# A change to a kernel

A Trainium2 kernel in raw Bass. Each change is traced through the code before it is run; then its result is given, and at the end why.

## The inputs

From the reference program:

~~~python
kernel_name = 'mk_conv_seq_d2_conv_nchw64_1021e3'
~~~

The reference program's inputs, by name, type and shape:

~~~text
x: float32 [16, 64, 64, 64]
L0_conv_conv_w1: float32 [64, 64, 3, 3]
L0_conv_conv_b1: float32 [64]
L0_conv_conv_w2: float32 [64, 64, 3, 3]
L0_conv_conv_b2: float32 [64]
L0_conv_in_proj_w: float32 [64, 256]
L0_conv_conv1d_w: float32 [128, 1, 4]
L0_conv_conv1d_b: float32 [128]
L0_conv_x_proj_w: float32 [128, 36]
L0_conv_dt_proj_w: float32 [4, 128]
L0_conv_dt_proj_b: float32 [128]
L0_conv_A_log: float32 [128, 16]
L0_conv_D: float32 [128]
L0_conv_out_proj_w: float32 [128, 64]
L1_conv_w_cam: float32 [64, 64]
L1_conv_w_q: float32 [32, 64]
L1_conv_w_k: float32 [32, 64]
L1_conv_w_v: float32 [64, 64]
L1_conv_w_bn: float32 [64, 128]
~~~

## The kernel

This version passes the check below. Parts that the changes do not touch are left out, as marked.

~~~python
from contextlib import ExitStack
import concourse.bass as bass
from concourse import mybir
F32 = mybir.dt.float32
BF16 = mybir.dt.bfloat16
ALU = mybir.AluOpType
ACT = mybir.ActivationFunctionType
AX_X = mybir.AxisListType.X
P = 128
IMAGES, CH, HH, WW = 16, 64, 64, 64
L = HH * WW
PAIRS = IMAGES // 2
PAD = HH + 2
D_INNER, D_STATE, D_CONV, DT_RANK = 128, 16, 4, 4
LEAK = 0.01
A_LOG_MAX = 84.0
CHUNK = 512
CHUNKS = L // CHUNK
ROWS = CHUNK // WW
DL = P // D_STATE
GROUPS = D_INNER // DL
BLOCK = 32
BLOCKS = D_INNER // BLOCK
GPB = BLOCK // DL
QDIM = CH // 2
QUARTER = 1024
QUARTERS = L // QUARTER
KT = L // P
NT = QUARTER // P
TICKS = CHUNKS * GROUPS
assert TICKS == QUARTERS * KT
# ... lines 32 to 38 stand in the diff
C_SUM = C_SEL + GPB * P
C_DEN = C_SUM + GPB * BLOCK
C_MASK = C_DEN + P
C_END = C_MASK + 4
def shape_constants():
    import numpy as np
    c = np.zeros((P, C_END), np.float32)
    c[:, C_ID:C_ID + P] = np.eye(P)
    for lane in range(P):
        for g in range(GPB):
            row = DL * g + lane % DL
            for s in range(3):
                c[BLOCK * s + row, C_SEL + P * g + lane] = 1
            c[lane, C_SUM + BLOCK * g + row] = 1
# ... lines 53 to 56 left out
    block = np.arange(P) // 32
    c[:, C_MASK] = -1.0 * (block >= 2)
    c[:, C_MASK + 1] = -1.0 * (block % 2 == 1)
# ... lines 60 to 66 stand in the diff
        span = MAX_TICKS
        if T < 0:
            q, t, span = 0, T + LEAD, LEAD - 4
        if q < QUARTERS and t < span:
            n = NT * CHUNKS
            ev += [("max", q, k) for k in range(n * t // span, n * (t + 1) // span)]
        if q < QUARTERS and t == span + 1:
            ev.append(("turn", q))
        if T == -LEAD:
            ev.insert(0, ("mix",))
        r = T % KT
        if T >= KT:
            done = T // KT - 1
            ev += [("den", done)] if r == 2 else [("res", done)] if r == 4 else []
    if mamba:
        c, r = T // GROUPS + 1, T % GROUPS
        if c < CHUNKS:
            name = {1: "xin", 2: "z", 6: "dt", 7: "B", 8: "C"}.get(r)
            ev += [(name, c)] if name else []
        c = T // GROUPS - 1
        if c >= 0:
# ... lines 88 to 93 stand in the diff
    x1_d = nc.dram_tensor("x1_d", [CH, L], F32, kind="Internal").ap()
    s1q_d = nc.dram_tensor("s1q_d", [P, L], BF16, kind="Internal").ap()
    t2q_d = nc.dram_tensor("t2q_d", [CH, L], BF16, kind="Internal").ap()
    s1k_d = nc.dram_tensor("s1k_d", [P, L], BF16, kind="Internal").ap()
    t2k_d = nc.dram_tensor("t2k_d", [CH, L], BF16, kind="Internal").ap()
    vt_d = nc.dram_tensor("vt_d", [P, KT, CH], F32, kind="Internal").ap()
    with ExitStack() as top:
        banks = [top.enter_context(nc.psum_tensor(f"bank{i}", [P, 512], F32)) for i in range(8)]
        convolutions(nc, banks, x, w1, b1, w2, b2, seq_d)
# ... lines 103 to 109 left out
def convolutions(nc, banks, x, w1, b1, w2, b2, seq_d):
    with ExitStack() as ctx:
        def sb(name, shape, dt=F32):
            return ctx.enter_context(nc.sbuf_tensor(name, shape, dt))
        def sem(name):
            return ctx.enter_context(nc.semaphore(name))
        wbd = [sb("w1bd", [P, 9, P]), sb("w2bd", [P, 9, P])]
        bias = sb("bias", [P, 2])
# ... lines 118 to 142 left out
        def pair(p):
            with nc.Block() as block:
# ... lines 145 to 157 left out
                def _(pe):
                    pe.wait_ge(loaded, 64)
                    for n in range(2 * CHUNKS):
# ... lines 161 to 166 left out
                        for tap in range(9):
                            dy, dx = tap // 3, tap % 3
                            mm = nc.tensor.matmul(
# ... lines 170 to 174 left out
                def _(act):
                    for n in range(2 * CHUNKS):
# ... lines 177 to 180 left out
                        nc.scalar.activation(biased[:, n % 2, :], banks[n % 8][:], ACT.Identity,
                                             bias=bias[:, conv:conv + 1]).then_inc(plus_bias, 1)
                @block.vector
                def _(dve):
                    for n in range(2 * CHUNKS):
# ... lines 186 to 195 left out
                        nc.vector.scalar_tensor_tensor(out=dst, in0=src, scalar=LEAK, in1=src, op0=ALU.mult,
                                                       op1=ALU.max).then_inc(leaky, 1)
            clear(nc, [loaded, summed, plus_bias, leaky, *stored])
        with nc.Fori(0, PAIRS) as p:
            pair(p)
# ... lines 201 to 207 stand in the diff
        def sem(name):
            return ctx.enter_context(nc.semaphore(name))
        cst = sb("cst", [P, C_END])
        selb = sb("selb", [P, GPB, P], BF16)
# ... lines 212 to 215 left out
        wout = sb("wout", [P, CH])
# ... lines 217 to 220 left out
        mixw = sb("mixw", [P, CH])
        small = sb("small", [P, 8 + 2 * GROUPS])
        taps, convb, dtb, dskip = small[:, 0:4], small[:, 4:5], small[:, 5:6], small[:, 6:7]
        alog, amat = small[:, 8:8 + GROUPS], small[:, 8 + GROUPS:8 + 2 * GROUPS]
        ones = sb("ones", [P, 32])
# ... lines 226 to 232 stand in the diff
        bbc = sb("bbc", [P, 2, CHUNK])
        cbc = sb("cbc", [P, 2, CHUNK])
        dtx = sb("dtx", [P, CHUNK])
# ... lines 236 to 241 left out
        stk = sb("stk", [96, 2, 2, BLOCKS, CHUNK])
        dA = sb("dA", [P, 2, CHUNK])
        hst = sb("hst", [P, SRING, CHUNK])
# ... lines 245 to 251 stand in the diff
        rest = sb("rest", [CH, 2, CHUNK])
        mid = sb("mid", [CH, 2, CHUNK], BF16)
        s1st = sb("s1st", [P, 2, CHUNK], BF16)
        t2st = sb("t2st", [CH, 2, CHUNK], BF16)
        xv = sb("xv", [P, 4, 2 * CH])
        energy = sb("energy", [CH, CH])
        s1k = sb("s1k", [P, L], BF16)
        t2k = sb("t2k", [P, L], BF16)
        s1q = sb("s1q", [P, 3, QUARTER], BF16)
        t2q = sb("t2q", [P, 3, QUARTER], BF16)
        vt = sb("vt", [P, KT, CH])
        pr = sb("pr", [P, PRING, 2, CHUNK])
        x1a = sb("x1a", [P, 2, QUARTER])
        mxp = sb("mxp", [P, NT, CHUNKS])
        mx = sb("mx", [P, NT])
        nmx = sb("nmx", [NT, 3, P])
        nm3 = sb("nm3", [NT, 3, P], BF16)
        accs = sb("accs", [P, CHUNK])
        dens = sb("dens", [P, CHUNK])
        rinv = dens
        res = sb("res", [P, CHUNK])
# ... lines 273 to 285 left out
        with nc.Block() as block:
# ... lines 287 to 294 left out
            def _(pool):
                nc.gpsimd.memset(t2k[CH:P, :], 0.0).then_inc(made, 1)
# ... lines 297 to 305 left out
            def _(pe):
                pe.wait_ge(got, 16 * len(loads))
                nc.tensor.matmul(AUX[:, 0:P], wdtt, wdt4, start=True, stop=True).then_inc(wps, 1)
                nc.tensor.matmul(YPS[0:CH, 0:CH], wvt, wbn2, start=True, stop=True).then_inc(wps, 1)
            @block.scalar
            def _(act):
                act.wait_ge(got, 16 * len(loads))
                act.wait_ge(capped, 1)
                nc.scalar.copy(selb[:].rearrange("p g n -> p (g n)"), cst[:, C_SEL:C_SUM])
                nc.scalar.activation(amat, alog, ACT.Exp).then_inc(wdone, 1)
                act.wait_ge(wdone, 1)
                nc.scalar.mul(amat, amat, -1.0)
                act.wait_ge(wps, 2)
                nc.scalar.copy(wdt[:], AUX[:, 0:P])
                nc.scalar.copy(wxv[0:CH, CH:2 * CH], YPS[0:CH, 0:CH])
# ... lines 321 to 341 stand in the diff
                    def load_seq(c):
                        sp.dma_start(seqt[0:CH, c % 2, :], seq_d[bass.ds(i_m, 1)].rearrange("a c l -> (a c) l")
                                     [:, c * CHUNK:(c + 1) * CHUNK]).then_inc(S[f"seq{c % 2}"], 16)
                    def load_q(q):
                        cols = slice(q * QUARTER, (q + 1) * QUARTER)
                        sp.dma_start(s1q[:, q % 3, :], s1q_d[:, cols]).then_inc(S[f"ld_q{q % 3}"], 16)
                        sp.dma_start(t2q[0:CH, q % 3, :], t2q_d[:, cols]).then_inc(S[f"ld_q{q % 3}"], 16)
# ... lines 349 to 354 left out
                    if attn:
                        load_q(0)
                        for k in range(QUARTERS):
                            cols = slice(k * QUARTER, (k + 1) * QUARTER)
                            sp.dma_start(s1k[:, cols], s1k_d[:, cols]).then_inc(S["ld_k"], 16)
                        sp.dma_start(t2k[0:CH, :], t2k_d).then_inc(S["ld_t"], 16)
                        sp.dma_start(vt[:], vt_d).then_inc(S["ld_v"], 16)
# ... lines 362 to 364 left out
                    for T in range(first, last):
                        if mamba:
# ... lines 367 to 385 left out
                            if c >= 0:
                                cols = slice(c * CHUNK, (c + 1) * CHUNK)
                                if r == 4:
                                    if attn and c == 0:
                                        sp.wait_ge(S["ld_x0"], 16)
# ... lines 391 to 394 left out
                                    sp.dma_start(x1_d[:, cols], x1c[0:CH, c % 2, :]).then_inc(S["st_x1"], 16)
                                if r == 9:
                                    if attn:
                                        q = c // 2
                                        sp.wait_ge(S[f"ld_q{q % 3}"], 32 * (q // 3 + 1))
                                        sp.wait_ge(S["ld_k"], 16 * QUARTERS)
                                        sp.wait_ge(S["ld_t"], 16)
                                    sp.wait_ge(S["split"], 4 * (c + 1))
                                    for w, (s1_d, t2_d) in enumerate(((s1q_d, t2q_d), (s1k_d, t2k_d))):
                                        sp.dma_start(s1_d[:, cols], s1st[:, w, :]).then_inc(S["st_split"], 16)
                                        sp.dma_start(t2_d[:, cols], t2st[:, w, :]).then_inc(S["st_split"], 16)
                                if r == 10:
                                    if attn:
                                        sp.wait_ge(S["ld_v"], 16)
                                    copied(sp, ("xv", c))
                                    sp.dma_start(vt_d[:, 4 * c:4 * (c + 1), :], xv[:, :, CH:2 * CH]).then_inc(
                                        S["st_vt"], 16)
# ... lines 412 to 418 stand in the diff
                                if q + 1 < QUARTERS:
                                    load_x1(q + 1)
                                copied(sp, ("res", q - 1))
                                for h in range(2):
                                    a = (q - 1) * QUARTER + h * CHUNK
                                    sp.dma_start(out[bass.ds(i_a, 1)].rearrange("a c l -> (a c) l")
                                                 [:, a:a + CHUNK], res[CH * h:CH * (h + 1), :]).then_inc(
                                        S["st_out"], 16)
                            q, t = (0, T + LEAD - (LEAD - 4)) if T < 0 else (q + 1, t - MAX_TICKS)
                            if q < QUARTERS and t == 2:
                                sp.wait_ge(S["nm3_in"], q + 1)
                                sp.wait_ge(S[f"ld_q{q % 3}"], 32 * (q // 3 + 1))
                                for s in range(3):
                                    sp.dma_start(t2q[CH + s:CH + s + 1, q % 3, :], nm3[:, s, :]).then_inc(
                                        S["nm_row"], 16)
                    if mamba:
                        sp.wait_ge(S["st_x1"], 16 * CHUNKS)
                        sp.wait_ge(S["st_split"], 64 * CHUNKS)
                        sp.wait_ge(S["st_vt"], 16 * CHUNKS)
                    if attn:
# ... lines 439 to 450 stand in the diff
                            if k == 0:
                                pe.wait_ge(S[f"ld_q{q % 3}"], 32 * (q // 3 + 1))
                            if q == 0 and nt == 0 and mc % 2 == 0:
                                pe.wait_ge(S["ld_k"], 16 * QUARTERS)
                            mm = nc.tensor.matmul(A[:], s1q[:, q % 3, nt * P:(nt + 1) * P],
                                                  s1k[:, mc * CHUNK:(mc + 1) * CHUNK], start=True, stop=True)
                        elif kind == "turn":
                            pe.wait_ge(S["max_in"], c + 1)
                            mm = nc.tensor.matmul(A[0:NT, 0:P], mx[:], ident, start=True, stop=True)
                        elif kind == "mix":
                            pe.wait_ge(S["catt_in"], 1)
                            mm = nc.tensor.matmul(A[0:CH, 0:CH], catt[:], wbn1[:], start=True, stop=True)
                        elif kind == "den":
                            pe.wait_ge(S["acc_in"], 2 * (c + 1))
                            mm = nc.tensor.matmul(A[:], cst[:, C_DEN:C_DEN + P], dens[:], start=True, stop=True)
                        elif kind == "res":
                            pe.wait_ge(S[f"ld_x{c % 2}"], 16 * (c // 2 + 1))
                            copied(pe, ("mix",))
                            for h in range(2):
                                mm = nc.tensor.matmul(A[CH * h:CH * (h + 1), :], mixw[:],
                                                      x1a[:, c % 2, h * CHUNK:(h + 1) * CHUNK],
                                                      start=True, stop=True)
                        elif kind in ("xin", "z"):
                            if kind == "xin":
                                pe.wait_ge(S[f"seq{c % 2}"], 16 * (c // 2 + 1))
                            o = 0 if kind == "xin" else D_INNER
                            mm = nc.tensor.matmul(A[:], win[:, o:o + D_INNER], seqt[:, c % 2, :],
                                                  start=True, stop=True)
                        elif kind in ("dt", "B", "C"):
                            pe.wait_ge(S["silu"], 2 * (c + 1))
                            w = {"dt": wdt, "B": wb, "C": wc}[kind]
# ... lines 482 to 488 stand in the diff
                                                  start=True, stop=True)
                        elif kind == "xv":
                            for t in range(4):
                                mm = nc.tensor.matmul(A[:, t * P:(t + 1) * P], x1c[:, c % 2, t * P:(t + 1) * P],
                                                      wxv[:], start=True, stop=True)
                        elif kind == "en":
                            copied(pe, ("xv", c))
# ... lines 496 to 516 stand in the diff
                        if T == 0:
                            pe.wait_ge(S["ld_v"], 16)
                        if t == 0 and q:
                            pe.wait_ge(S["acc_in"], 2 * q)
                        for h in range(2):
                            mm = nc.tensor.matmul(ACC[CH * h:CH * (h + 1), :], vt[:, t, :],
                                                  pr[:, T % PRING, h, :], start=t == 0, stop=t == KT - 1)
                        mm.then_inc(S["pv"], 1)
                    def sums(T):
                        t = T % KT
                        for par in range(2):
                            for h in range(2):
                                o = 64 * par + 32 * h
# ... lines 530 to 580 stand in the diff
                        n[0] += 1
                        ins.then_inc(S["astep"], 1)
                        act.wait_ge(S["astep"], n[0])
                    def event(e):
                        kind, c = e[0], e[-1]
                        if kind == "xin":
                            if c:
                                if c >= 2:
                                    act.wait_ge(S["conv"], c - 1)
                                nc.scalar.copy(xin[:, c % 2, 0:D_CONV - 1],
# ... lines 591 to 625 stand in the diff
                            if c:
# ... lines 627 to 633 stand in the diff
                            nc.scalar.activation(catt[:], energy[:], ACT.Exp, bias=cst1[:, 0:1],
                                                 accum_out=cst1[:, 1:2]).then_inc(S["cexp"], 1)
                        if attn and 0 <= T < TICKS:
# ... lines 637 to 664 stand in the diff
                                link(nc.scalar.activation(em[:], dtx[:], ACT.Abs))
                                nc.scalar.activation(em[:], em[:], ACT.Exp, scale=-1.0).then_inc(S["em_in"], 1)
                                act.wait_ge(S["em1_in"], c + 1)
                                nc.scalar.activation(lnm[:], em1[:], ACT.Ln).then_inc(S["ln_in"], 1)
                            c = T // GROUPS - 1
                            if c >= 0 and r == 7:
                                for w in range(2):
                                    act.wait_ge(S["rest_in"], 2 * c + w + 1)
                                    nc.scalar.copy(mid[:, w, :], rest[:, w, :]).then_inc(S["mid_in"], 1)
                @block.vector
                def _(dve):
                    steps = [0]
                    def link(ins):
                        steps[0] += 1
                        ins.then_inc(S["dstep"], 1)
                        dve.wait_ge(S["dstep"], steps[0])
                    def event(e):
                        kind, c = e[0], e[-1]
# ... lines 683 to 690 stand in the diff
                        elif kind == "turn":
# ... lines 692 to 699 stand in the diff
                            link(nc.vector.tensor_copy(nm3[:, 1, :], nmx[:, 1, :]))
                            nc.vector.tensor_tensor(nm3[:, 2, :], nmx[:, 1, :], nm3[:, 1, :],
# ... lines 702 to 727 stand in the diff
                        if attn and T == first:
                            link(nc.vector.tensor_reduce(cst1[:, 0:1], energy[:], AX_X, ALU.max, negate=True))
                            dve.wait_ge(S["cexp"], 1)
# ... lines 731 to 737 stand in the diff
                            dve.wait_ge(S["pv"], KT * q)
                            if q >= 2:
                                copied(dve, ("res", q - 2))
                            nc.vector.tensor_copy(accs[:], ACC[:]).then_inc(S["acc_in"], 1)
                            dve.wait_ge(S["den"], KT * q // 2)
# ... lines 743 to 770 stand in the diff
                            event(e)
                        if mamba:
                            c = c0 + 1
                            if c < CHUNKS and r == 0 and c == 0:
                                nc.vector.memset(xin[:, 0, 0:D_CONV - 1], 0.0).then_inc(S["xin_in"], 1)
                            if c < CHUNKS and r in (3, 4):
                                x_ = xin[:, c % 2, :]
                                if r == 3:
                                    dve.wait_ge(S["xin_in"], c + 1)
                                    copied(dve, ("xin", c))
                                    if c:
                                        dve.wait_ge(S["silu"], 2 * c)
                                    link(nc.vector.tensor_scalar(cacc[:], x_[:, 0:CHUNK], taps[:, 0:1], convb,
                                                                 ALU.mult, ALU.add))
                                for k in ((1,), (2, 3))[r - 3]:
                                    ins = nc.vector.scalar_tensor_tensor(
# ... lines 787 to 790 left out
                                    else:
                                        ins.then_inc(S["conv"], 1)
# ... lines 793 to 814 left out
                            if c >= 0 and r in (6, 7, 8):
                                for w in range(2):
                                    m1 = cst[:, C_MASK + w:C_MASK + w + 1]
                                    m2 = cst[0:CH, C_MASK + 2 + w:C_MASK + 3 + w]
                                    if r == 6:
                                        dve.wait_ge(S["qk_in"], 2 * c + w + 1)
                                        if c:
                                            dve.wait_ge(S["st_split"], 64 * c)
                                        nc.vector.scalar_tensor_tensor(
                                            out=rest[:, w, :], in0=head[0:CH, w, :], scalar=m2, in1=full[0:CH, w, :],
                                            op0=ALU.mult, op1=ALU.add).then_inc(S["rest_in"], 1)
                                    if r == 7:
                                        nc.vector.scalar_tensor_tensor(
                                            out=s1st[:, w, :], in0=head[:, w, :], scalar=m1, in1=full[:, w, :],
                                            op0=ALU.mult, op1=ALU.add).then_inc(S["split"], 1)
                                    if r == 8:
                                        dve.wait_ge(S["mid_in"], 2 * c + w + 1)
                                        nc.vector.scalar_tensor_tensor(
                                            out=t2st[:, w, :], in0=mid[:, w, :], scalar=m2, in1=rest[:, w, :],
                                            op0=ALU.mult, op1=ALU.add).then_inc(S["split"], 1)
                @block.gpsimd
                def _(pool):
                    if not mamba:
# ... lines 838 to 840 left out
                    for T in range(first, last):
                        c0, r = T // GROUPS, T % GROUPS
                        if 0 <= T < TICKS:
                            if r == 0:
# ... lines 845 to 859 stand in the diff
                            pool.wait_ge(S["du_in"], c + 1)
                            nc.gpsimd.tensor_tensor(usp[:, 1, :], usp[:, 0, :], hi(usp[:, 0, :]),
# ... lines 862 to 865 left out
            clear(nc, list(S.values()))
# ... lines 867 to 908 left out
~~~

## The check

Each version is built for the chip and then run in the instruction-level simulator with its race detector on. The run must end, and the outputs must be finite and agree with the reference within bounds. A version can fail by a data race, a semaphore race, a deadlock, NaN or inf, wrong values, a read of memory that it has not written, or a refusal by the build. The simulator fills memory that was never written with NaN and refuses most reads of bytes that still belong to an earlier tile.

## Change 1, to the kernel above

~~~diff
--- before.py
+++ after.py
@@ -32,7 +32,7 @@
 LEAD, TAIL = GROUPS, 12
 PRING = 4
 SRING = 4
-HRING = 3
+HRING = 6
 MAX_TICKS = KT - 4
 C_ID = 0
 C_SEL = C_ID + P
@@ -60,7 +60,10 @@
     c[:, C_MASK + 2] = -1.0 * (block == 1)
     c[:, C_MASK + 3] = -1.0 * (block == 0)
     return c
-def events_of_tick(T, mamba, attn):
+def group_of(T):
+    k = T % GROUPS
+    return k % BLOCKS * GPB + k // BLOCKS
+def small_uses(T, mamba, attn):
     ev = []
     if attn:
         q, t = T // KT + 1, T % KT
@@ -88,6 +91,26 @@
             name = {3: "out", 4: "q", 5: "k", 9: "xv", 10: "en"}.get(r)
             ev += [(name, c)] if name else []
     return ev
+def plan_of_tick(T, mamba, attn):
+    uses, plan = small_uses(T, mamba, attn), []
+    if attn and 0 <= T < TICKS:
+        plan += [("S", T, 0), ("S", T, 1)]
+    if mamba and 0 <= T + 1 < TICKS:
+        plan.append(("D", T + 1))
+    plan += uses[0:1]
+    if attn and 1 <= T <= TICKS:
+        plan.append(("PV", T - 1))
+    plan += uses[1:2]
+    if mamba and 0 <= T + 1 < TICKS:
+        plan.append(("U", T + 1))
+    if attn and 1 <= T <= TICKS and T % 2 == 0:
+        plan.append(("SUM", T - 1))
+    if mamba and T >= BLOCKS + 1 and (T - BLOCKS - 1) % BLOCKS == 0 and (T - BLOCKS - 1) < TICKS:
+        plan.append(("Y", (T - BLOCKS - 1) // BLOCKS))
+    return plan + uses[2:]
+NOT_RING = ("PV", "U", "SUM", "Y")
+DVE_READS = ("max", "turn", "mix", "den", "res", "en")
+RING = 3
 def build(nc, x, w1, b1, w2, b2, w_in, cw, cb, w_dt_t, w_dt, dt_b, w_b, w_c, a_log, skip, w_out,
           w_cam_t, w_q4, w_k4, w_v, w_bn1_t, w_bn2_t, consts, out):
     seq_d = nc.dram_tensor("seq_d", [IMAGES, CH, L], F32, kind="Internal").ap()
@@ -201,7 +224,8 @@
 def pipeline(nc, banks, seq_d, scratch, w_in, cw, cb, w_dt_t, w_dt, dt_b, w_b, w_c, a_log, skip,
              w_out, w_cam_t, w_q4, w_k4, w_v, w_bn1_t, w_bn2_t, consts, out):
     x1_d, s1q_d, t2q_d, s1k_d, t2k_d, vt_d = scratch
-    SA, SB, ACC, DEN, DPS, UPS, YPS, AUX = banks
+    RB, UB, (ACC, DEN, YPS) = banks[0:RING], banks[RING:RING + 2], banks[RING + 2:]
+    AUX = RB[0]
     with ExitStack() as ctx:
         def sb(name, shape, dt=F32):
             return ctx.enter_context(nc.sbuf_tensor(name, shape, dt))
@@ -226,7 +250,6 @@
         ident = cst[:, C_ID:C_ID + P]
         seqt = sb("seqt", [P, 2, CHUNK])
         xin = sb("xin", [P, 2, CHUNK + D_CONV - 1])
-        zraw = sb("zraw", [P, CHUNK])
         cacc = sb("cacc", [P, CHUNK])
         u = sb("u", [P, 2, CHUNK])
         zs = sb("zs", [P, 2, CHUNK])
@@ -245,7 +268,6 @@
         carry = sb("carry", [P, GROUPS])
         hc = sb("hc", [P, HRING, CHUNK])
         ysb = sb("ysb", [P, CHUNK])
-        y2 = sb("y2", [P, CHUNK])
         x1c = sb("x1c", [P, 2, CHUNK])
         full = sb("full", [P, 2, CHUNK])
         head = sb("head", [P, 2, CHUNK], BF16)
@@ -321,21 +343,33 @@
         clear(nc, [zeroed, got, capped, made, wps, wdone])
         names = """seq0 seq1 xin_in conv silu em_in em1_in ln_in delta_in
                    du_in dres ures stk0 stk1 d_full da_in u_full dbu_in scan carried hc_in y_mm y_in y2_in
-                   st_x1 qk_in rest_in mid_in split st_split st_vt aux_full aux_free
-                   s_full p_full pv den ld_k ld_t ld_v ld_q0 ld_q1 ld_q2 ld_x0 ld_x1 max_in cexp nm3_in
+                   st_x1 qk_in rest_in mid_in split st_split st_vt ring_full act_read dve_read
+                   p_full pv den ld_k ld_t ld_v ld_q0 ld_q1 ld_q2 ld_x0 ld_x1 max_in cexp nm3_in
                    nm_row acc_in st_out catt_in dstep astep gstep""".split()
         S = {n: sem(n) for n in names}
         def image(mamba, attn, i_m, i_a):
             first, last = -LEAD, TICKS + TAIL
-            number, count = {}, 0
+            uses, number, read, reads = [], {}, {}, {"act_read": 0, "dve_read": 0}
             for T in range(first, last):
-                for e in events_of_tick(T, mamba, attn):
-                    number[e] = count
-                    count += 1
+                for e in plan_of_tick(T, mamba, attn):
+                    if e[0] in NOT_RING:
+                        continue
+                    number[e] = len(uses)
+                    uses.append(e)
+                    if e[0] == "S":
+                        read[e] = ("p_full", 2 * e[1] + e[2] + 1)
+                    elif e[0] == "D":
+                        read[e] = ("da_in", e[1] + 1)
+                    else:
+                        sem_of = "dve_read" if e[0] in DVE_READS else "act_read"
+                        reads[sem_of] += 1
+                        read[e] = (sem_of, reads[sem_of])
+            def bank_of(e):
+                return RB[number[e] % RING]
             def full_wait(eng, e):
-                eng.wait_ge(S["aux_full"], number[e] + 1)
+                eng.wait_ge(S["ring_full"], number[e] + 1)
             def copied(eng, e):
-                eng.wait_ge(S["aux_free"], number[e] + 1)
+                eng.wait_ge(S[read[e][0]], read[e][1])
             with nc.Block() as block:
                 @block.sync
                 def _(sp):
@@ -412,7 +446,8 @@
                         if attn:
                             q, t = T // KT, T % KT
                             if T >= 0 and t == 2 and q + 2 < QUARTERS:
-                                sp.wait_ge(S["s_full"], 2 * KT * q)
+                                if q:
+                                    full_wait(sp, ("S", KT * q - 1, 1))
                                 load_q(q + 2)
                             if T >= KT and t == 6:
                                 full_wait(sp, ("res", q - 1))
@@ -439,12 +474,13 @@
                         sp.wait_ge(S["st_out"], 32 * QUARTERS)
                 @block.tensor
                 def _(pe):
+                    def take_bank(e):
+                        if number[e] >= RING:
+                            copied(pe, uses[number[e] - RING])
+                        return bank_of(e)
                     def event(e):
-                        n = number[e]
-                        if n:
-                            pe.wait_ge(S["aux_free"], n)
                         kind, c = e[0], e[-1]
-                        A = AUX
+                        A = take_bank(e)
                         if kind == "max":
                             q, k = e[1], e[2]
                             nt, mc = k // CHUNKS, k % CHUNKS
@@ -482,7 +518,7 @@
                             mm = nc.tensor.matmul(A[:], w[:], u[:, c % 2, :], start=True, stop=True)
                         elif kind == "out":
                             pe.wait_ge(S["y2_in"], c + 1)
-                            mm = nc.tensor.matmul(A[0:CH, :], wout[:], y2[:], start=True, stop=True)
+                            mm = nc.tensor.matmul(A[0:CH, :], wout[:], ysb[:], start=True, stop=True)
                         elif kind in ("q", "k"):
                             copied(pe, ("out", c))
                             mm = nc.tensor.matmul(A[:], (wq if kind == "q" else wk)[:], x1c[:, c % 2, :],
@@ -496,21 +532,20 @@
                             for t in range(4):
                                 mm = nc.tensor.matmul(A[0:CH, 0:CH], xv[:, t, 0:CH], xv[:, t, 0:CH],
                                                       start=t == 0, stop=t == 3)
-                        mm.then_inc(S["aux_full"], 1)
-                    def scores(T):
+                        mm.then_inc(S["ring_full"], 1)
+                    def scores(e):
+                        T, h = e[1:]
                         q, t = T // KT, T % KT
                         if t == 0:
                             pe.wait_ge(S["nm_row"], 48 * (q + 1))
                         if T == 0:
                             pe.wait_ge(S["ld_t"], 16)
-                        for h, bank in enumerate((SA, SB)):
-                            if T >= 1:
-                                pe.wait_ge(S["p_full"], 2 * T - 1 + h)
-                            cols = slice(h * CHUNK, (h + 1) * CHUNK)
-                            nc.tensor.matmul(bank[:], s1k[:, t * P:(t + 1) * P], s1q[:, q % 3, cols],
-                                             start=True, stop=False)
-                            nc.tensor.matmul(bank[:], t2k[:, t * P:(t + 1) * P], t2q[:, q % 3, cols],
-                                             start=False, stop=True).then_inc(S["s_full"], 1)
+                        bank = take_bank(e)
+                        cols = slice(h * CHUNK, (h + 1) * CHUNK)
+                        nc.tensor.matmul(bank[:], s1k[:, t * P:(t + 1) * P], s1q[:, q % 3, cols],
+                                         start=True, stop=False)
+                        nc.tensor.matmul(bank[:], t2k[:, t * P:(t + 1) * P], t2q[:, q % 3, cols],
+                                         start=False, stop=True).then_inc(S["ring_full"], 1)
                     def values(T):
                         q, t = T // KT, T % KT
                         pe.wait_ge(S["p_full"], 2 * T + 2)
@@ -530,51 +565,42 @@
                                 mm = nc.tensor.matmul(DEN[o:o + 32, :], ones[:], pr[:, (T - 1 + par) % PRING, h, :],
                                                       start=t == 1, stop=t == KT - 1, tile_position=(0, o))
                         mm.then_inc(S["den"], 1)
-                    def reduce_states(T):
-                        g = T % GROUPS
-                        if g == 0 and T:
-                            pe.wait_ge(S["y_in"], T // GROUPS)
-                        pe.wait_ge(S["hc_in"], T + 1)
-                        j, gl = g // GPB, g % GPB
-                        nc.tensor.matmul(YPS[BLOCK * j:BLOCK * (j + 1), :],
-                                         cst[:, C_SUM + BLOCK * gl:C_SUM + BLOCK * (gl + 1)], hc[:, T % HRING, :],
-                                         start=gl == 0, stop=gl == GPB - 1,
-                                         tile_position=(0, BLOCK * j)).then_inc(S["y_mm"], 1)
-                    def spread(T):
-                        c, g = T // GROUPS, T % GROUPS
-                        j, gl = g // GPB, g % GPB
-                        if g == 0:
+                    def reduce_states(b):
+                        gl = b % GPB
+                        if gl == 0 and b:
+                            pe.wait_ge(S["y_in"], b // GPB)
+                        pe.wait_ge(S["hc_in"], BLOCKS * (b + 1))
+                        for j in range(BLOCKS):
+                            mm = nc.tensor.matmul(YPS[BLOCK * j:BLOCK * (j + 1), :],
+                                                  cst[:, C_SUM + BLOCK * gl:C_SUM + BLOCK * (gl + 1)],
+                                                  hc[:, (BLOCKS * b + j) % HRING, :],
+                                                  start=gl == 0, stop=gl == GPB - 1, tile_position=(0, BLOCK * j))
+                        mm.then_inc(S["y_mm"], 1)
+                    def spread(T, w, bank):
+                        c, g = T // GROUPS, group_of(T)
+                        if T % GROUPS == 0:
                             pe.wait_ge(S[f"stk{c % 2}"], 16 * 6 * BLOCKS * (c // 2 + 1))
-                        if T:
-                            pe.wait_ge(S["da_in"], T)
-                        nc.tensor.matmul(DPS[:], selb[0:96, gl, :],
-                                         stk[:, c % 2, 0, j, :].bitcast(BF16)[:, 1::2],
-                                         start=True, stop=True).then_inc(S["d_full"], 1)
-                        if T:
-                            pe.wait_ge(S["scan"], T)
-                        nc.tensor.matmul(UPS[:], selb[0:96, gl, :],
-                                         stk[:, c % 2, 1, j, :].bitcast(BF16)[:, 1::2],
-                                         start=True, stop=True).then_inc(S["u_full"], 1)
+                        return nc.tensor.matmul(bank[:], selb[0:96, g % GPB, :],
+                                                stk[:, c % 2, w, g // GPB, :].bitcast(BF16)[:, 1::2],
+                                                start=True, stop=True)
                     for T in range(first, last):
-                        ev = events_of_tick(T, mamba, attn)
-                        if attn and 0 <= T < TICKS:
-                            scores(T)
-                        for e in ev[0:1]:
-                            event(e)
-                        if attn and 1 <= T <= TICKS:
-                            values(T - 1)
-                        for e in ev[1:2]:
-                            event(e)
-                        if attn and 1 <= T <= TICKS and T % 2 == 0:
-                            sums(T - 1)
-                        if mamba and 2 <= T < TICKS + 2:
-                            reduce_states(T - 2)
-                        for e in ev[2:3]:
-                            event(e)
-                        if mamba and 0 <= T + 1 < TICKS:
-                            spread(T + 1)
-                        for e in ev[3:]:
-                            event(e)
+                        for e in plan_of_tick(T, mamba, attn):
+                            if e[0] == "S":
+                                scores(e)
+                            elif e[0] == "D":
+                                spread(e[1], 0, take_bank(e)).then_inc(S["ring_full"], 1)
+                            elif e[0] == "U":
+                                if e[1] >= 2:
+                                    pe.wait_ge(S["scan"], e[1] - 1)
+                                spread(e[1], 1, UB[e[1] % 2]).then_inc(S["u_full"], 1)
+                            elif e[0] == "PV":
+                                values(e[1])
+                            elif e[0] == "SUM":
+                                sums(e[1])
+                            elif e[0] == "Y":
+                                reduce_states(e[1])
+                            else:
+                                event(e)
                 @block.scalar
                 def _(act):
                     def link(ins, n=[0]):
@@ -591,35 +617,37 @@
                                                xin[:, (c - 1) % 2, CHUNK:CHUNK + D_CONV - 1]).then_inc(
                                     S["xin_in"], 1)
                             full_wait(act, e)
-                            nc.scalar.copy(xin[:, c % 2, D_CONV - 1:], AUX[:]).then_inc(S["aux_free"], 1)
+                            nc.scalar.copy(xin[:, c % 2, D_CONV - 1:], bank_of(e)[:]).then_inc(S["act_read"], 1)
                             copied(act, e)
                         elif kind == "z":
+                            if c >= 2:
+                                act.wait_ge(S["y2_in"], c - 1)
                             full_wait(act, e)
-                            nc.scalar.copy(zraw[:], AUX[:]).then_inc(S["aux_free"], 1)
+                            nc.scalar.copy(zs[:, c % 2, :], bank_of(e)[:]).then_inc(S["act_read"], 1)
                             copied(act, e)
                         elif kind == "dt":
                             if c:
                                 act.wait_ge(S["delta_in"], c)
                             full_wait(act, e)
-                            nc.scalar.activation(dtx[:], AUX[:], ACT.Identity, bias=dtb).then_inc(S["aux_free"], 1)
+                            nc.scalar.activation(dtx[:], bank_of(e)[:], ACT.Identity, bias=dtb).then_inc(S["act_read"], 1)
                             copied(act, e)
                         elif kind in ("B", "C"):
                             if c >= 2:
                                 act.wait_ge(S["dbu_in" if kind == "B" else "hc_in"], GROUPS * (c - 1))
                             full_wait(act, e)
-                            nc.scalar.copy((bbc if kind == "B" else cbc)[:, c % 2, :], AUX[:]).then_inc(
-                                S["aux_free"], 1)
+                            nc.scalar.copy((bbc if kind == "B" else cbc)[:, c % 2, :], bank_of(e)[:]).then_inc(
+                                S["act_read"], 1)
                         elif kind == "out":
                             if c:
                                 act.wait_ge(S["st_x1"], 16 * c)
                             full_wait(act, e)
-                            nc.scalar.copy(x1c[0:CH, c % 2, :], AUX[0:CH, :]).then_inc(S["aux_free"], 1)
+                            nc.scalar.copy(x1c[0:CH, c % 2, :], bank_of(e)[0:CH, :]).then_inc(S["act_read"], 1)
                         elif kind in ("q", "k"):
                             w = 0 if kind == "q" else 1
                             if c:
                                 act.wait_ge(S["split"], 4 * c)
                             full_wait(act, e)
-                            nc.scalar.copy(full[:, w, :], AUX[:]).then_inc(S["aux_free"], 1)
+                            nc.scalar.copy(full[:, w, :], bank_of(e)[:]).then_inc(S["act_read"], 1)
                             copied(act, e)
                             nc.scalar.copy(head[:, w, :], full[:, w, :]).then_inc(S["qk_in"], 1)
                         elif kind == "xv":
@@ -627,7 +655,7 @@
                                 copied(act, ("en", c - 1))
                                 act.wait_ge(S["st_vt"], 16 * c)
                             full_wait(act, e)
-                            nc.scalar.copy(xv[:].rearrange("p t n -> p (t n)"), AUX[:]).then_inc(S["aux_free"], 1)
+                            nc.scalar.copy(xv[:].rearrange("p t n -> p (t n)"), bank_of(e)[:]).then_inc(S["act_read"], 1)
                     for T in range(first, last):
                         if attn and T == first:
                             act.wait_ge(S["dstep"], 1)
@@ -637,28 +665,28 @@
                             if T >= PRING:
                                 act.wait_ge(S["pv"], T - PRING + 1)
                                 act.wait_ge(S["den"], (T - PRING) // 2 + 1)
-                            for h, bank in enumerate((SA, SB)):
-                                act.wait_ge(S["s_full"], 2 * T + h + 1)
-                                nc.scalar.activation(pr[:, T % PRING, h, :], bank[:], ACT.Exp).then_inc(
-                                    S["p_full"], 1)
-                        if mamba and 0 <= T < TICKS:
-                            act.wait_ge(S["d_full"], T + 1)
-                            if T >= 2:
-                                act.wait_ge(S["scan"], T - 1)
-                            nc.scalar.activation(dA[:, T % 2, :], DPS[:], ACT.Exp,
-                                                 scale=amat[:, T % GROUPS:T % GROUPS + 1]).then_inc(S["da_in"], 1)
+                            for h in range(2):
+                                full_wait(act, ("S", T, h))
+                                nc.scalar.activation(pr[:, T % PRING, h, :], bank_of(("S", T, h))[:],
+                                                     ACT.Exp).then_inc(S["p_full"], 1)
+                        if mamba and 0 <= T + 1 < TICKS:
+                            full_wait(act, ("D", T + 1))
+                            if T >= 1:
+                                act.wait_ge(S["scan"], T)
+                            g = group_of(T + 1)
+                            nc.scalar.activation(dA[:, (T + 1) % 2, :], bank_of(("D", T + 1))[:], ACT.Exp,
+                                                 scale=amat[:, g:g + 1]).then_inc(S["da_in"], 1)
                         if mamba and 1 <= T <= TICKS:
                             act.wait_ge(S["scan"], T)
-                            nc.scalar.copy(carry[:, (T - 1) % GROUPS:(T - 1) % GROUPS + 1],
+                            g = group_of(T - 1)
+                            nc.scalar.copy(carry[:, g:g + 1],
                                            hst[:, (T - 1) % SRING, CHUNK - 1:CHUNK]).then_inc(S["carried"], 1)
-                        for e in events_of_tick(T, mamba, attn):
+                        for e in small_uses(T, mamba, attn):
                             event(e)
                         if mamba:
                             c, r = T // GROUPS + 1, T % GROUPS
                             if c < CHUNKS and r == 5:
-                                if c >= 2:
-                                    act.wait_ge(S["y2_in"], c - 1)
-                                nc.scalar.activation(zs[:, c % 2, :], zraw[:], ACT.Silu).then_inc(S["silu"], 1)
+                                nc.scalar.activation(zs[:, c % 2, :], zs[:, c % 2, :], ACT.Silu).then_inc(S["silu"], 1)
                                 act.wait_ge(S["conv"], c + 1)
                                 nc.scalar.activation(u[:, c % 2, :], cacc[:], ACT.Silu).then_inc(S["silu"], 1)
                             if c < CHUNKS and r == 8:
@@ -683,8 +711,8 @@
                         if kind == "max":
                             q, k = e[1], e[2]
                             full_wait(dve, e)
-                            nc.vector.reduce_max(mxp[:, k // CHUNKS, k % CHUNKS:k % CHUNKS + 1], AUX[:],
-                                                 AX_X).then_inc(S["aux_free"], 1)
+                            nc.vector.reduce_max(mxp[:, k // CHUNKS, k % CHUNKS:k % CHUNKS + 1], bank_of(e)[:],
+                                                 AX_X).then_inc(S["dve_read"], 1)
                             if k == NT * CHUNKS - 1:
                                 copied(dve, e)
                                 nc.vector.tensor_reduce(mx[:], mxp[:], AX_X, ALU.max).then_inc(S["max_in"], 1)
@@ -692,8 +720,8 @@
                             full_wait(dve, e)
                             if c:
                                 dve.wait_ge(S["nm_row"], 48 * c)
-                            nc.vector.tensor_scalar(nmx[:, 0, :], AUX[0:NT, 0:P], -1.0, None,
-                                                    ALU.mult).then_inc(S["aux_free"], 1)
+                            nc.vector.tensor_scalar(nmx[:, 0, :], bank_of(e)[0:NT, 0:P], -1.0, None,
+                                                    ALU.mult).then_inc(S["dve_read"], 1)
                             copied(dve, e)
                             link(nc.vector.tensor_copy(nm3[:, 0, :], nmx[:, 0, :]))
                             link(nc.vector.tensor_tensor(nmx[:, 1, :], nmx[:, 0, :], nm3[:, 0, :], ALU.subtract))
@@ -702,26 +730,26 @@
                                                     ALU.subtract).then_inc(S["nm3_in"], 1)
                         elif kind == "mix":
                             full_wait(dve, e)
-                            nc.vector.tensor_tensor(mixw[0:CH, :], AUX[0:CH, 0:CH], cst[0:CH, C_ID:C_ID + CH],
-                                                    ALU.add).then_inc(S["aux_free"], 1)
+                            nc.vector.tensor_tensor(mixw[0:CH, :], bank_of(e)[0:CH, 0:CH], cst[0:CH, C_ID:C_ID + CH],
+                                                    ALU.add).then_inc(S["dve_read"], 1)
                         elif kind == "den":
                             full_wait(dve, e)
-                            nc.vector.reciprocal(rinv[:], AUX[:]).then_inc(S["aux_free"], 1)
+                            nc.vector.reciprocal(rinv[:], bank_of(e)[:]).then_inc(S["dve_read"], 1)
                             copied(dve, e)
                             link(nc.vector.tensor_tensor(accs[:], accs[:], rinv[:], ALU.mult))
                         elif kind == "res":
                             full_wait(dve, e)
                             if c:
                                 dve.wait_ge(S["st_out"], 32 * c)
-                            nc.vector.tensor_tensor(res[:], accs[:], AUX[:], ALU.add).then_inc(S["aux_free"], 1)
+                            nc.vector.tensor_tensor(res[:], accs[:], bank_of(e)[:], ALU.add).then_inc(S["dve_read"], 1)
                         elif kind == "en":
                             full_wait(dve, e)
                             if c == 0:
-                                ins = nc.vector.tensor_copy(energy[:], AUX[0:CH, 0:CH])
+                                ins = nc.vector.tensor_copy(energy[:], bank_of(e)[0:CH, 0:CH])
                             else:
                                 copied(dve, ("en", c - 1))
-                                ins = nc.vector.tensor_tensor(energy[:], energy[:], AUX[0:CH, 0:CH], ALU.add)
-                            ins.then_inc(S["aux_free"], 1)
+                                ins = nc.vector.tensor_tensor(energy[:], energy[:], bank_of(e)[0:CH, 0:CH], ALU.add)
+                            ins.then_inc(S["dve_read"], 1)
                     def hi(t):
                         return t.bitcast(BF16)[:, 1::2]
                     for T in range(first, last):
@@ -731,7 +759,7 @@
                             link(nc.vector.reciprocal(cst1[:, 2:3], cst1[:, 1:2]))
                             nc.vector.tensor_scalar(catt[:], catt[:], cst1[:, 2:3], None, ALU.mult).then_inc(
                                 S["catt_in"], 1)
-                        ev = events_of_tick(T, mamba, attn)
+                        ev = small_uses(T, mamba, attn)
                         c0, r = T // GROUPS, T % GROUPS
                         if attn and T >= KT and T % KT == 1:
                             q = T // KT
@@ -743,28 +771,28 @@
                             nc.vector.tensor_copy(dens[:], DEN[:]).then_inc(S["acc_in"], 1)
                         if mamba and c0 - 1 >= 0 and r == 2:
                             c = c0 - 1
-                            dve.wait_ge(S["y_mm"], GROUPS * (c + 1))
+                            dve.wait_ge(S["y_mm"], GPB * (c + 1))
                             if c:
-                                dve.wait_ge(S["y2_in"], c)
+                                full_wait(dve, ("out", c - 1))
                             nc.vector.scalar_tensor_tensor(out=ysb[:], in0=u[:, c % 2, :], scalar=dskip, in1=YPS[:],
                                                            op0=ALU.mult, op1=ALU.add).then_inc(S["y_in"], 1)
                         if mamba and 0 <= T < TICKS:
                             dve.wait_ge(S["u_full"], T + 1)
                             if r == 0:
                                 copied(dve, ("B", c0))
-                            nc.vector.tensor_tensor(UPS[:], UPS[:], bbc[:, c0 % 2, :], ALU.mult).then_inc(
+                            nc.vector.tensor_tensor(UB[T % 2][:], UB[T % 2][:], bbc[:, c0 % 2, :], ALU.mult).then_inc(
                                 S["dbu_in"], 1)
                         for e in ev[0:1]:
                             event(e)
                         if mamba and 0 <= T < TICKS:
-                            g = T % GROUPS
+                            g = group_of(T)
                             dve.wait_ge(S["dbu_in"], T + 1)
                             dve.wait_ge(S["da_in"], T + 1)
                             if T >= SRING:
                                 dve.wait_ge(S["hc_in"], T - SRING + 1)
                                 dve.wait_ge(S["carried"], T - SRING + 1)
                             nc.vector.tensor_tensor_scan(
-                                hst[:, T % SRING, :], dA[:, T % 2, :], UPS[:],
+                                hst[:, T % SRING, :], dA[:, T % 2, :], UB[T % 2][:],
                                 carry[:, g:g + 1] if c0 else 0.0, ALU.mult, ALU.add).then_inc(
                                 S["scan"], 1)
                         for e in ev[1:]:
@@ -845,15 +873,13 @@
                                 copied(pool, ("C", c0))
                             pool.wait_ge(S["scan"], T + 1)
                             if T >= HRING:
-                                pool.wait_ge(S["y_mm"], T - HRING + 1)
+                                pool.wait_ge(S["y_mm"], (T - HRING) // BLOCKS + 1)
                             nc.gpsimd.tensor_tensor(hc[:, T % HRING, :], hst[:, T % SRING, :], cbc[:, c0 % 2, :],
                                                     ALU.mult).then_inc(S["hc_in"], 1)
                         c = c0 - 1
                         if c >= 0 and r == 2:
                             pool.wait_ge(S["y_in"], c + 1)
-                            if c:
-                                full_wait(pool, ("out", c - 1))
-                            nc.gpsimd.tensor_tensor(y2[:], ysb[:], zs[:, c % 2, :], ALU.mult).then_inc(
+                            nc.gpsimd.tensor_tensor(ysb[:], ysb[:], zs[:, c % 2, :], ALU.mult).then_inc(
                                 S["y2_in"], 1)
                         c = c0 + 1
                         if c < CHUNKS and r == 10:
~~~

### Trace

1. Hunks in order.
- `HRING` goes 3 to 6, so `hc` has six slots.
- `group_of` and `plan_of_tick` are new, and `small_uses` is `events_of_tick` renamed.
- PSUM is repartitioned: `RB` = banks 0-2, `UB` = 3-4, ACC/DEN/YPS = 5-7, `AUX = RB[0]`.
- `zraw` and `y2` are removed.
- `aux_full`, `aux_free` and `s_full` become `ring_full`, `act_read` and `dve_read`. `number`, `uses` and `read` are built from the plan.
- SP's q reload waits on the S use of the ring.
- PE gets `take_bank`, `scores(e)`, batched `reduce_states(b)`, a split `spread`, and `out` reading `ysb`.
- ACT computes dA one tick earlier, reads ring banks, and applies Silu in place on `zs`.
- DVE uses ring banks and `UB[T % 2]`. Its `y_mm` threshold is `GPB`, and the `ysb` guard is `full_wait(out)`.
- Pool's `y_mm` wait is batched and it multiplies in place on `ysb`.

2. Constants: DL=8, GROUPS=16, BLOCKS=4, GPB=4, KT=32, TICKS=128, ticks -16..139. Banks: 3+2+3=8, so the unpack is legal. Setup uses AUX=bank 0 and YPS=bank 7, in a block before the image.

3. Does `group_of` agree with the batched sum? For k=4·gl+j, `group_of` gives 4j+gl. Batch b reads slots `(4b+j) % 6` with gl=b%4 and writes quadrant j. Tick T=4b+j has group 4j+gl, so g//GPB=j and g%GPB=gl. `spread`, `amat[:, g:g+1]`, `carry[:, g:g+1]` and the scan use the same g. T=5: k=5, g=1·4+1=5; T=6: g=9; T=15: g=15. The mapping is a permutation of 0..15. Each quadrant starts at gl=0 and stops at gl=3. The Trainium skill's PSUM page makes the written-bits region bank × quadrant, so the four open groups do not clear each other.

4. Can `hc` be overwritten early? Pool at T=6 waits `(0)//4+1=1`, batch 0, which read slots 0-3. T=9 waits 1 (slot 3), and T=10 waits 2 (slot 4, tick 4, batch 1). T=127 waits 121//4+1=31, and tick 121 is in batch 30. The increment rides the last of four matmuls. PE issues batch b at tick 4b+5 after `hc_in >= 4(b+1)`. Pool at tick 4b+6 therefore needs only the previous PE tick. The last batch, 31, is at tick 129, inside the loop. Nothing overtakes here.

5. YPS: DVE at tick 16(c+1)+2 waits `y_mm >= 4(c+1)`. Batch 4c+3 is at tick 16(c+1)+1. The next chunk's first batch, at 16(c+1)+5, waits `y_in >= b // GPB` = c+1. For c=7, DVE runs at tick 130 with 32 batches issued. Counts agree.

6. Do ring numbers match the increments? PE walks the same plan, and every S, D and small use increments `ring_full` once on its last matmul. PE matmuls complete in order per the skill. `act_read` numbers follow plan order; uses[0:1], [1:2], [2:] preserve list order, and ACT walks `small_uses` in that order. DVE walks ev[0:1], then ev[1:]. Members match: max, turn, mix, den, res and en increment `dve_read`; xin, z, dt, B, C, out, q, k and xv increment `act_read`. S reads are p_full 2T+h+1 and D reads are da_in index+1. Each semaphore has one incrementing engine, so no wait is met by a different increment.

7. Is a bank rewritten during a read? Use n waits for the reader of n-3, which held the same bank. First three uses of an image have no predecessor, and the block boundary and `clear` precede them. For U: `if e[1] >= 2: wait scan >= e[1]-1`. U(2) waits scan 1, the scan of tick 0, last reader of UB[0]. U(127) waits 126. DVE's in-place multiply waits `u_full >= T+1`, and the scan waits `dbu_in`.

8. dA slots: at ACT tick T, dA[(T+1)%2] was last read by scan T-1, and the wait is scan >= T. At T=-1 and T=0 both slots are fresh. Scan T waits `da_in >= T+1`, issued at ACT tick T-1. The last is D(127) at tick 126.

9. Does the three-deep ring make a cycle? Take tick 34 in a mixed image, with maxes, den, z. PE order: S0, S1, D(35), m1, PV, m2, U, SUM, remaining maxes, den, z. m1 needs exp S0 and m2 needs exp S1; a third max needs da of D(35), which ACT does before its events after scan 34 (DVE tick 33). Den waits `acc_in`, given at the start of DVE tick 33. Later uses need m1 or m2. DVE reads m2 after scan 34, whose da_in came at ACT tick 33. No arrow points forward.

10. Does the new `y2_in` wait in `z` close a cycle? At tick 18, c=2, ACT waits y2_in >= 1. Pool supplies it after hc(18), needing scan 19, y_mm 4 and y_in 1. DVE tick 18 does ysb (y_mm 4, PE tick 17), multiplies, reads m1 (needs S0's exp, before z on ACT), then scans. That scan needs da_in 19, carried 15 and hc_in 15, all earlier. None needs z.
At r=8, ACT's ln waits on DVE, whose ring reads need only maxes; these precede C in PE, and ACT has already given their banks. This closes too.

11. D(16) now stands ahead of PE's small uses of tick 15, and ACT waits for it there. If a stk producer ran at r=15 behind ev[0] on DVE, a cycle would arise. The printed Pool stage is at r=10; the DVE lines 793-814 and SP lines 367-385 are left out, so this stays unproved either way.

12. `d_full` remains in `names`, but the printed PE code no longer increments it. Printed readers of it are gone. A left-out stk refill wait could name it; the lines are not shown, and no hang can be rested on it. `u_full` still counts to 128 and follows D(T) in PE order.

13. `ysb` in place: DVE writes, Pool multiplies after `y_in`, `out` waits `y2_in >= c+1`, and DVE's next write waits `full_wait(("out", c-1))`. At tick 34 it waits for out 0, issued at tick 19. Pool's write is ordered through PE's wait. Operands are fp32 SBUF, legal for Pool and PE.

14. `zs` in place: the z copy writes zs[c%2] after y2_in >= c-1, which ends Pool's read of chunk c-2. `copied(act, e)` waits for the copy's completion, and Silu follows at r=5. Pool's read is behind the silu, dt, scan and y chain.

15. Carry: the scan reads carry[g] written for T-16, and `carried >= T-3` covers it. ACT rewrites it after scan >= T. SP's reload at T=32 waits for S(31,1), the last reader of slot 0; q=0 loads the untouched slot 2.

16. Space: `hc` adds 6144 bytes, and `zraw` and `y2` free 4096, net +2048. The full total includes unseen buffers, so it cannot be formed.

17. Weighing: no printed line gives a fault. The riskiest new access is PE's reuse of a ring bank across two reader engines, closed by `copied(pe, uses[number[e] - RING])`. Residual doubt lies in left-out waits on `d_full` and in the earlier D position, either of which would show as a hang. The forecast is that the version passes.

Verdict before the run: it passes the check (chance of passing: 83 in 100).

### Result

The version passed the check.

## Why change 1 passed

A near version deadlocked:

~~~text
DeadlockException: Deadlock detected!
simulate(): machine quiescent with 20 timeline(s) still parked — deadlock:
  The program has branches, so an instruction said to be still to come may never run.
  Core 0: SP is stuck at I-4775 (DMACopy, kernel.py:381): s_full (Sem148) is 0 and must be >= 64. Nothing found on this core adds to it.
  Core 0: PL is stuck at I-11837 (EventSemaphore, just before kernel.py:876): scan (Sem132) is 47 and must be >= 48. DVE I-9999 (TensorScalarPtr, kernel.py:793) adds 1 on each pass of its loop, and DVE is stuck in that loop at I-10646; 127 more instructions would add to it.
[cut]
~~~

From that version to this one:

~~~diff
--- before.py
+++ after.py
@@ -345,5 +345,5 @@
                    du_in dres ures stk0 stk1 d_full da_in u_full dbu_in scan carried hc_in y_mm y_in y2_in
                    st_x1 qk_in rest_in mid_in split st_split st_vt ring_full act_read dve_read
-                   s_full p_full pv den ld_k ld_t ld_v ld_q0 ld_q1 ld_q2 ld_x0 ld_x1 max_in cexp nm3_in
+                   p_full pv den ld_k ld_t ld_v ld_q0 ld_q1 ld_q2 ld_x0 ld_x1 max_in cexp nm3_in
                    nm_row acc_in st_out catt_in dstep astep gstep""".split()
         S = {n: sem(n) for n in names}
@@ -447,5 +447,6 @@
                             q, t = T // KT, T % KT
                             if T >= 0 and t == 2 and q + 2 < QUARTERS:
-                                sp.wait_ge(S["s_full"], 2 * KT * q)
+                                if q:
+                                    full_wait(sp, ("S", KT * q - 1, 1))
                                 load_q(q + 2)
                             if T >= KT and t == 6:
~~~

The split of PSUM into a shared three-bank ring removed `s_full`'s only increment: `scores` now ends in `.then_inc(S["ring_full"], 1)`. Any wait left on the old name for a value above 0 would never be met.

SP's q reload held such a wait. It is reached for q = 0 (T = 2) and q = 1 (T = 34). The near version kept `sp.wait_ge(S["s_full"], 2 * KT * q)`: 0 at T = 2, which passes, and 2·32·1 = 64 at T = 34. The message says exactly this: `s_full` "is 0 and must be >= 64. Nothing found on this core adds to it". SP's later transfers then stop. Pool, waiting for `scan` 48, and DVE are likely held up behind them.

The passing version waits `full_wait(sp, ("S", KT * q - 1, 1))`, that is S(31,1). This is the last score matmul on slot 0, which `load_q(3)` overwrites. `number` comes from the same plan that PE walks, each use adds one to `ring_full`, and a skill page says PE matmuls complete in order. The count therefore means S(31,1) has finished reading. For q = 0 no wait is needed, since slot 2 has not yet been used in that image.

The deciding rule, that a wait needs an increment still present, comes from the code and the message.

On a chip. No chip run of this version is shown, and a pass in the simulator leaves that open.

The trace in hindsight. The forecast was right. Step 6 (every ring use adds to `ring_full` in plan order) with step 15 (SP's reload) decided it, though step 15 gave the line only a sentence.

Step 15, "SP's reload at T=32": `t == 2` puts it at T = 34.

Step 9, "a third max needs da of D(35)" and "Later uses need m1 or m2": tick 34 has only two maxes (k = 4, 5), so `den` is the third use after D(35) and needs its `da_in`. The order still closes.

Step 10's remark on r = 8 rests on the unprinted producer of `em1_in`. Steps 11 and 12 left doubts on unprinted lines; the pass settles both for the simulator.

To carry over. When a change merges or renames completion semaphores, list every wait on the old name on every queue, DMA issuers included, and evaluate its threshold on later trips: a first threshold of 0 hides a semaphore nobody increments.
